# A change to a kernel

A Trainium2 kernel in Tile for eight cores. Each change is traced through the code before it is run; then its result is given, and at the end why.

## The inputs

From the reference program:

~~~python
kernel_name = 'mk_adaln_d1_jaxref_r8_2eb056'
~~~

The reference program's inputs, by name, type and shape, before any split over the cores:

~~~text
L0_attn_x: bfloat16 [2, 1024, 128]
L0_attn_W_dq: bfloat16 [128, 32]
L0_attn_W_uq: bfloat16 [32, 128]
L0_attn_W_dkv: bfloat16 [128, 32]
L0_attn_W_uk: bfloat16 [32, 128]
L0_attn_W_uv: bfloat16 [32, 128]
L0_attn_W_o: bfloat16 [128, 128]
L0_ffn_Wr1: bfloat16 [128, 32]
L0_ffn_br1: bfloat16 [32]
L0_ffn_Wr2: bfloat16 [32, 8]
L0_ffn_br2: bfloat16 [8]
L0_ffn_Ws1: bfloat16 [128, 512]
L0_ffn_bs1: bfloat16 [512]
L0_ffn_Ws2: bfloat16 [512, 128]
L0_ffn_bs2: bfloat16 [128]
L0_ffn_We1: bfloat16 [8, 128, 512]
L0_ffn_be1: bfloat16 [8, 512]
L0_ffn_We2: bfloat16 [8, 512, 128]
L0_ffn_be2: bfloat16 [8, 128]
L0_c: bfloat16 [2, 128]
L0_wmod: bfloat16 [128, 768]
~~~

## The kernel

This version passes the check below.

~~~python
import concourse.bass as bass
from concourse import mybir
import ml_dtypes
import numpy as np
F32 = mybir.dt.float32
BF16 = mybir.dt.bfloat16
ALU = mybir.AluOpType
ACTF = mybir.ActivationFunctionType
AX = mybir.AxisListType
ENG = mybir.EngineType
RG = [list(range(8))]
NEG = -1.0e30
S_LEN = 1024
NT = 8
NWARM = 0
T2 = 128
ORDER = [3, 7, 6, 5, 4, 2, 1, 0]
PIECES = [[3, 5, 6, 7], [0, 1, 2, 4]]
def runs(tiles):
    r = []
    for j, t in enumerate(tiles):
        if r and r[-1][1] + r[-1][2] == t:
            r[-1][2] += 1
        else:
            r.append([j, t, 1])
    return r
def input_shard_spec():
    cols = (None, ("core_b", "hbm"))
    return {
        "L0_attn_x": ("core_a", None, None),
        "L0_c": ("core_a", None),
        "L0_attn_W_uq": cols,
        "L0_attn_W_uk": cols,
        "L0_attn_W_uv": cols,
    }
def bc(ap, shape):
    return ap.to_broadcast(shape)
def kernel(tc, ins, outs):
    nc = tc.nc
    out = outs[0][:]
    ins = {k: v[:] for k, v in ins.items()}
    pe, act, dve, pool = nc.tensor, nc.scalar, nc.vector, nc.gpsimd
    import contextlib
    with contextlib.ExitStack() as ctx:
        ctx.enter_context(tc.manual_schedule(engines={ENG.Activation, ENG.PE, ENG.DVE, ENG.SP}))
        sb = ctx.enter_context(tc.sbuf_pool(name="sb", bufs=1))
        wk = ctx.enter_context(tc.sbuf_pool(name="wk", bufs=2))
        ps_mx = ctx.enter_context(tc.psum_pool(name="ps_mx", bufs=2))
        ps_ex = ctx.enter_context(tc.psum_pool(name="ps_ex", bufs=4))
        def bank(shape, dt, name):
            return ps_ex.tile(shape, dt, name=name, tag="ex")
        x = ins["L0_attn_x"]
        xs = sb.tile([128, NT, 128], BF16, name="xs")
        xr = x[0].rearrange("(t p) c -> p t c", p=128)
        crow = sb.tile([1, 128], BF16, name="crow")
        wmod = sb.tile([128, 6, 128], BF16, name="wmod")
        wmr = ins["L0_wmod"].rearrange("k (s d) -> k s d", s=6)
        wd = sb.tile([128, 64], BF16, name="wd")
        wu = sb.tile([32, 96], BF16, name="wu")
        for i, n in enumerate(("uq", "uk", "uv")):
            nc.gpsimd.dma_start(out=wu[:, 32 * i:32 * i + 32], in_=ins["L0_attn_W_" + n])
        nc.sync.dma_start(out=crow[:], in_=ins["L0_c"])
        nc.sync.dma_start(out=xs[:, 0:4, :], in_=xr[:, 0:4, :])
        nc.sync.dma_start(out=wd[:, 0:32], in_=ins["L0_attn_W_dq"])
        nc.sync.dma_start(out=wd[:, 32:64], in_=ins["L0_attn_W_dkv"])
        nc.sync.dma_start(out=wmod[:, 0:2, :], in_=wmr[:, 0:2, :])
        nc.sync.dma_start(out=xs[:, 4:8, :], in_=xr[:, 4:8, :])
        ftab = np.zeros((8, 128, 6), dtype=np.float32)
        for r in range(8):
            ftab[r, :, r // 4] = 1.0
            ftab[r, :, 2 + r % 4] = 1.0
        fd = nc.inline_tensor(ftab, name="c_flags")
        eye = np.eye(128, dtype=np.float32)
        mq = np.where(np.tril(np.ones((128, 128))) > 0, 0.0, NEG).astype(np.float32)
        cd = nc.inline_tensor(np.concatenate([eye, mq, mq.T], axis=1).astype(ml_dtypes.bfloat16), name="c_masks")
        masks = sb.tile([128, 3, 128], BF16, name="masks")
        nc.scalar.dma_start(out=masks[:], in_=cd[:].rearrange("p (a b) -> p a b", a=3))
        identb = masks[:, 0, :]
        maskq = masks[:, 1, :]
        maskt = masks[:, 2, :]
        identf = sb.tile([128, 128], F32, name="identf")
        wmask = sb.tile([128, 896], BF16, name="wmask")
        pool.memset(wmask[:, 0:384], 0.0)
        pool.memset(wmask[:, 512:896], 0.0)
        pool.tensor_copy(wmask[:, 384:512], maskq)
        wmaskt = sb.tile([128, 896], BF16, name="wmaskt")
        pool.memset(wmaskt[:, 0:384], 0.0)
        pool.memset(wmaskt[:, 512:896], 0.0)
        pool.tensor_copy(wmaskt[:, 384:512], maskt)
        cent = sb.tile([128, 128], F32, name="cent")
        wz = sb.tile([128, 512], BF16, name="wz")
        dve.memset(wz[:], 0.0)
        dm = ps_mx.tile([128, 2, 512], F32, name="dm", tag="mx")
        qps = ps_mx.tile([128, 2, 512], F32, name="qps", tag="mx")
        def warm(n):
            for _ in range(n):
                pe.matmul(dm[:, 0, :], lhsT=wz[:, 0:128], rhs=wz[:], start=True, stop=True)
        warm(4)
        act.preload_act_table(ACTF.Exp)
        ones1 = sb.tile([1, 1], BF16, name="ones1")
        dve.memset(ones1[:], 1.0)
        mhalf = sb.tile([128, NT], F32, name="mhalf")
        pool.memset(mhalf[:], -0.5)
        econst = sb.tile([128, 8], F32, name="econst")
        pool.memset(econst[:], 2.718281828459045)
        Qc = sb.tile([128, NT, 4, 32], BF16, name="Qc")
        Kc = sb.tile([128, NT, 4, 32], BF16, name="Kc")
        Vt = sb.tile([128, NT, 4, 32], BF16, name="Vt")
        dve.memset(Qc[:, :, :, 24:32], 0.0)
        dve.memset(Kc[:, :, :, 25:32], 0.0)
        dve.memset(Kc[:, :, :, 24:25], 1.0)
        pool.memset(Vt[:, :, :, 9:32], 0.0)
        pool.memset(Vt[:, :, :, 8:9], 1.0)
        cps = bank([128, 512], F32, "cps")
        pe.matmul(cps[:, 0:1], lhsT=crow[:], rhs=ones1[:], start=True, stop=True)
        warm(2)
        th = sb.tile([128, 1], F32, name="th")
        act.activation(th[:], cps[:, 0:1], ACTF.Tanh, scale=0.5)
        scu = sb.tile([128, 1], F32, name="scu")
        dve.scalar_tensor_tensor(scu[:], th[:], 1.0, cps[:, 0:1], ALU.add, ALU.mult)
        sc = sb.tile([128, 1], F32, name="sc")
        dve.tensor_scalar(sc[:], scu[:], 0.5, None, ALU.mult)
        sch = sb.tile([128, 2], BF16, name="sch")
        dve.tensor_scalar(sch[:, 0:1], scu[:], 0.5, None, ALU.mult)
        dve.tensor_tensor(sch[:, 1:2], sc[:], sch[:, 0:1], ALU.subtract)
        xT = sb.tile([128, S_LEN], BF16, name="xT")
        qkv = sb.tile([128, NT, 96], F32, name="qkv")
        st = sb.tile([128, NT, 6], F32, name="st")
        rstd = [sb.tile([128, 4], F32, name=f"rstd{i}") for i in range(2)]
        dd = [sb.tile([128, 4], F32, name=f"dd{i}") for i in range(2)]
        d2 = [sb.tile([128, 4], F32, name=f"d2{i}") for i in range(2)]
        s2 = [sb.tile([128, 4], F32, name=f"s2{i}") for i in range(2)]
        ve = [sb.tile([128, 4], F32, name=f"ve{i}") for i in range(2)]
        KQT = sb.tile([128, 2, S_LEN], BF16, name="KQT")
        KT = KQT[:, 0, :]
        QT = KQT[:, 1, :]
        KTs = sb.tile([128, S_LEN], BF16, name="KTs")
        QTm = sb.tile([128, S_LEN], BF16, name="QTm")
        def stats_a(ts):
            for t in ts:
                dve.bn_stats(st[:, t, :], xs[:, t, :])
        def stats_b(hf):
            stats_c(hf)
            stats_d(hf)
        def stats_c(hf):
            hs = slice(4 * hf, 4 * hf + 4)
            dve.tensor_tensor(dd[hf][:], st[:, hs, 1], st[:, hs, 4], ALU.subtract)
            dve.scalar_tensor_tensor(s2[hf][:], st[:, hs, 2], 128e-5, st[:, hs, 5], ALU.add, ALU.add)
        def stats_d(hf):
            dve.scalar_tensor_tensor(d2[hf][:], dd[hf][:], 0.25, dd[hf][:], ALU.mult, ALU.mult)
            dve.scalar_tensor_tensor(ve[hf][:], s2[hf][:], 1.0 / 128, d2[hf][:], ALU.mult, ALU.add)
            pool.tensor_tensor(rstd[hf][:], ve[hf][:], mhalf[:, 0:4], ALU.pow)
        def xtrans(hf):
            cs = slice(512 * hf, 512 * hf + 512)
            xps = bank([128, 4, 128], BF16, "xps")
            for j in range(4):
                pe.transpose(xps[:, j, :], xs[:, 4 * hf + j, :], identb)
            act.copy(xT[:, cs], xps[:].rearrange("p a b -> p (a b)"))
        dve.tensor_scalar(cent[:], identb, -1.0 / 128, None, ALU.add)
        stats_a(range(0, 4))
        stats_b(0)
        wps = bank([32, 256], BF16, "wps")
        pe.transpose(wps[:, 0:128], wd[:, 0:32], identb)
        pe.transpose(wps[:, 128:256], wd[:, 32:64], identb)
        wdt = sb.tile([32, 256], BF16, name="wdt")
        act.copy(wdt[:], wps[:])
        mps = bank([128, 512], F32, "mps")
        for i, seg in enumerate((1, 0)):
            pe.matmul(mps[:, i:i + 1], lhsT=wmod[:, seg, :], rhs=sch[:, 0:1], start=True, stop=False)
            pe.matmul(mps[:, i:i + 1], lhsT=wmod[:, seg, :], rhs=sch[:, 1:2], start=False, stop=True)
        ca1 = sb.tile([128, 1], F32, name="ca1")
        act.activation(ca1[:], mps[:, 0:1], ACTF.Copy, bias=1.0)
        sa1 = sb.tile([128, 1], F32, name="sa1")
        act.copy(sa1[:], mps[:, 1:2])
        weff_ps = bank([128, 512], F32, "weff_ps")
        pe.matmul(weff_ps[:, 0:32], lhsT=wdt[:, 0:128], rhs=wu[:, 0:32], start=True, stop=True)
        pe.matmul(weff_ps[:, 32:96], lhsT=wdt[:, 128:256], rhs=wu[:, 32:96], start=True, stop=True)
        wp = sb.tile([128, 96], F32, name="wp")
        xtrans(0)
        dve.tensor_scalar(wp[:], weff_ps[:, 0:96], ca1[:], None, ALU.mult)
        weff = sb.tile([128, 96], F32, name="weff")
        w2ps = bank([128, 512], F32, "w2ps")
        pe.matmul(w2ps[:, 0:96], lhsT=cent[:], rhs=wp[:], start=True, stop=True)
        wh = sb.tile([128, 96], BF16, name="wh")
        wl = sb.tile([128, 96], BF16, name="wl")
        act.copy(wh[:], w2ps[:, 0:96])
        act.copy(weff[:], weff_ps[:, 0:96])
        stats_a(range(4, 6))
        dve.tensor_tensor(wl[:], w2ps[:, 0:96], wh[:], ALU.subtract)
        stats_a(range(6, 8))
        xtrans(1)
        cst = sb.tile([128, 96], F32, name="cst")
        q4 = [qps[:, hf, :].rearrange("p (a b) -> p a b", a=4) for hf in range(2)]
        def qkv_mm(hf):
            for j in range(4):
                t = 4 * hf + j
                pe.matmul(q4[hf][:, j, 0:96], lhsT=xT[:, 128 * t:128 * t + 128], rhs=wh[:], start=True, stop=False)
                pe.matmul(q4[hf][:, j, 0:96], lhsT=xT[:, 128 * t:128 * t + 128], rhs=wl[:], start=False, stop=True)
        def qkv_ev(hf, c):
            hs = slice(4 * hf, 4 * hf + 4)
            w = c.stop - c.start
            dve.tensor_tensor(qkv[:, hs, c], q4[hf][:, :, c], bc(rstd[hf][:].unsqueeze(2), [128, 4, w]), ALU.mult)
        qf = [sb.tile([128, 4, 32], F32, name=f"qf{hf}") for hf in range(2)]
        def heads(ap):
            return ap.rearrange("p t (h d) -> p t h d", h=4)
        def k_split(hf):
            hs = slice(4 * hf, 4 * hf + 4)
            kin = heads(qkv[:, hs, 32:64])
            dve.tensor_copy(Kc[:, hs, :, 0:8], kin)
            act.copy(Kc[:, hs, :, 16:24], kin)
            dve.tensor_tensor(Kc[:, hs, :, 8:16], kin, Kc[:, hs, :, 0:8], ALU.subtract)
        def q_split(hf, eng):
            hs = slice(4 * hf, 4 * hf + 4)
            qin = heads(qf[hf][:])
            eng.tensor_tensor(qf[hf][:], qkv[:, hs, 0:32], bc(cst[:, 0:32].unsqueeze(1), [128, 4, 32]), ALU.add)
            eng.tensor_copy(Qc[:, hs, :, 0:8], qin)
            act.copy(Qc[:, hs, :, 8:16], qin)
            eng.tensor_tensor(Qc[:, hs, :, 16:24], qin, Qc[:, hs, :, 0:8], ALU.subtract)
        def act_ev(hf, c):
            for j in range(4):
                act.activation(qkv[:, 4 * hf + j, c], q4[hf][:, j, c], ACTF.Copy, scale=rstd[hf][:, j:j + 1])
        def split_v(hf):
            hs = slice(4 * hf, 4 * hf + 4)
            vf = sb.tile([128, 4, 32], F32, name=f"vf{hf}")
            pool.tensor_tensor(vf[:], qkv[:, hs, 64:96], bc(cst[:, 64:96].unsqueeze(1), [128, 4, 32]), ALU.add)
            pool.tensor_copy(Vt[:, hs, :, 0:8], heads(vf[:]))
        def ktrans(hf, i):
            cs = slice(512 * hf, 512 * hf + 512)
            src = (Kc, Qc)[i]
            tps = bank([128, 512], BF16, "ktps")
            for j in range(4):
                pe.transpose(tps[:, 128 * j:128 * j + 128],
                             src[:, 4 * hf + j, :, :].rearrange("p h d -> p (h d)"), identb)
            if i == 0:
                act.copy(KQT[:, i, cs], tps[:])
                for p in range(2):
                    nc.sync.dma_start(out=KTs[64 * p:64 * p + 64, cs], in_=KQT[64 - 64 * p:128 - 64 * p, 0, cs])
            elif hf:
                act.copy(KQT[:, i, cs], tps[:])
            else:
                dve.tensor_copy(KQT[:, i, cs], tps[:])
        CQ, CK, CV = slice(0, 32), slice(32, 64), slice(64, 96)
        qkv_mm(0)
        cops = bank([128, 512], F32, "cops")
        pe.matmul(cops[:, 0:96], lhsT=bc(sa1[:], [128, 128]), rhs=weff[:], start=True, stop=True)
        act.copy(cst[:], cops[:, 0:96])
        stats_c(1)
        qkv_ev(0, CK)
        qkv_ev(0, CQ)
        qkv_mm(1)
        k_split(0)
        stats_d(1)
        q_split(0, dve)
        warm(2)
        ktrans(0, 0)
        ktrans(0, 1)
        act_ev(1, slice(0, 96))
        q_split(1, pool)
        dve.tensor_copy(identf[:], identb)
        w1 = sb.tile([128, 9, 512], BF16, name="w1")
        w2 = sb.tile([128, 9, 4, 128], BF16, name="w2")
        nc.sync.dma_start(out=wmod[:, 2:6, :], in_=wmr[:, 2:6, :])
        wo = sb.tile([128, 128], BF16, name="wo")
        nc.sync.dma_start(out=wo[:], in_=ins["L0_attn_W_o"])
        pid = nc.sync.partition_id()
        flags = sb.tile([128, 6], F32, name="flags")
        nc.sync.dma_start(out=flags[:], in_=fd[bass.ds(pid, 1), :, :].rearrange("o p f -> (o p) f"))
        b1 = sb.tile([128, 128], BF16, name="b1")
        b2 = sb.tile([9, 128], BF16, name="b2")
        wr1 = sb.tile([128, 32], BF16, name="wr1")
        wr2 = sb.tile([33, 8], BF16, name="wr2")
        br1r = sb.tile([1, 32], BF16, name="br1r")
        FI = sb.tile([128, 6, 128], BF16, name="FI")
        dve.memset(b1[64:96, :], 0.0)
        r1s = [sb.tile([33, T2], BF16, name=f"r1_{i}") for i in range(2)]
        Gs = [sb.tile([T2, 9], BF16, name=f"G_{i}") for i in range(2)]
        for i in range(2):
            pool.memset(r1s[i][32:33, :], 1.0)
            pool.memset(Gs[i][:, 8:9], 1.0)
        iota8 = sb.tile([128, 8], F32, name="iota8")
        pool.iota(iota8[:], pattern=[[1, 8]], base=0, channel_multiplier=0,
                  allow_small_or_imprecise_dtypes=True)
        sbT = sb.tile([128, 1], F32, name="sbT")
        cbT = sb.tile([128, 1], F32, name="cbT")
        gs = sb.tile([128, 2, 128], F32, name="gs")
        gab = sb.tile([128, 2, 128], F32, name="gab")
        wob = sb.tile([128, 128], BF16, name="wob")
        br1 = sb.tile([32, 1], F32, name="br1")
        gbt = gab[:, 1, :]
        rgb = sb.tile([128, 128], F32, name="rgb")
        def clampg(dst, src, nm, shape):
            hi = wk.tile(shape, F32, name="hi" + nm, tag="ghi")
            lo = wk.tile(shape, F32, name="lo" + nm, tag="glo")
            sg = wk.tile(shape, F32, name="sg" + nm, tag="gsg")
            pool.tensor_scalar(hi[:], src, 0.25, None, ALU.max)
            pool.tensor_scalar(lo[:], src, -0.25, None, ALU.min)
            pool.tensor_scalar(sg[:], src, 0.0, None, ALU.is_ge)
            pool.tensor_tensor(hi[:], hi[:], lo[:], ALU.subtract)
            pool.tensor_tensor(hi[:], hi[:], sg[:], ALU.mult)
            pool.tensor_tensor(dst, hi[:], lo[:], ALU.add)
        def mod():
            gaps = bank([128, 512], F32, "gaps")
            for i, seg in enumerate((2, 5)):
                o = slice(128 * i, 128 * i + 128)
                for k in range(2):
                    pe.matmul(gaps[:, o], lhsT=bc(sch[:, k:k + 1], [128, 128]), rhs=wmod[:, seg, :],
                              start=(k == 0), stop=(k == 1))
            for i, seg in enumerate((3, 4)):
                for k in range(2):
                    pe.matmul(gaps[:, 256 + i:257 + i], lhsT=wmod[:, seg, :], rhs=sch[:, k:k + 1],
                              start=(k == 0), stop=(k == 1))
            pe.matmul(gaps[0:32, 260:261], lhsT=br1r[:], rhs=ones1[:], start=True, stop=True)
            act.copy(gs[:].rearrange("p b c -> p (b c)"), gaps[:, 0:256])
            act.copy(sbT[:], gaps[:, 256:257])
            act.activation(cbT[:], gaps[:, 257:258], ACTF.Copy, bias=1.0)
            act.copy(br1[:], gaps[0:32, 260:261])
            clampg(gab[:], gs[:], "a", [128, 2, 128])
            pool.tensor_tensor(wob[:], gab[:, 0, :], wo[:], ALU.mult)
        pm = sb.tile([128, NT, 2, 4], F32, name="pm")
        def chunks(qt):
            n = 128 * (qt + 1)
            return [(0, n)] if n <= 512 else [(0, 512), (512, n)]
        class MUnit:
            def __init__(self, qt, p, a, b):
                self.qt, self.p, self.a, self.b = qt, p, a, b
                self.last = b == 128 * (qt + 1)
            def masks(self):
                self.mx = ps_mx.tile([128, 2, 512], F32, name="mx", tag="mx")
                n = self.b - self.a
                w = 512
                pe.matmul(self.mx[:, 0, 0:w], lhsT=identb, rhs=wmask[:, 512 - n:512 - n + w] if self.last else wz[:],
                          start=True, stop=False, skip_group_check=True)
                if self.last:
                    for j in (1,):
                        pe.matmul(self.mx[:, j, self.b - 128 - self.a:self.b - self.a], lhsT=identb, rhs=maskq,
                                  start=True, stop=False, skip_group_check=True)
            def scores(self):
                qt, a, b, mx = self.qt, self.a, self.b, self.mx
                h0 = 2 * self.p
                for j in range(2):
                    hp = slice(32 * (h0 + j), 32 * (h0 + j) + 32)
                    pe.matmul(mx[:, j, 0:b - a], lhsT=QT[hp, 128 * qt:128 * qt + 128], rhs=KT[hp, a:b],
                              start=not self.last and j > 0, stop=True, skip_group_check=True,
                              tile_position=(32 * (h0 + j), 0))
                if a == 0 and self.last:
                    dve.tensor_reduce(Qc[:, qt, h0:h0 + 2, 24:25], mx[:, :, 0:b], AX.X, ALU.max, negate=True)
                else:
                    dve.tensor_reduce(pm[:, qt, a // 512, h0:h0 + 2], mx[:, :, 0:b - a], AX.X, ALU.max)
                    if a:
                        dve.tensor_reduce(Qc[:, qt, h0:h0 + 2, 24:25],
                                          pm[:, qt, :, h0:h0 + 2].rearrange("p s h -> p h s"), AX.X, ALU.max,
                                          negate=True)
        def fin(qt, p):
            q0 = 128 * qt
            rows = slice(64 - 64 * p, 128 - 64 * p)
            tps = bank([128, 512], F32, "ftps")
            pe.matmul(tps[rows, 0:128], lhsT=Qc[:, qt, 2 * p:2 * p + 2, :].rearrange("p h d -> p (h d)"), rhs=identb,
                      start=True, stop=True, tile_position=(0, 64 - 64 * p))
            act.copy(QTm[rows, q0:q0 + 128], tps[rows, 0:128])
        pts = {}
        tail = [False]
        class EUnit:
            def __init__(self, qt, p, a, b):
                self.qt, self.p, self.a, self.b = qt, p, a, b
                self.ks = list(range(a // 128, b // 128))
                self.last = b == 128 * (qt + 1)
            def masks(self):
                used = self.b - self.a
                if tail[0] and self.qt != 1:
                    self.ex2 = ps_mx.tile([128, 2, 512], F32, name="ex2", tag="mx")
                    self.exs = [self.ex2[:, 0, :], self.ex2[:, 1, :]]
                else:
                    self.ex2 = None
                    self.exs = [bank([128, 512], F32, "ex") for _ in range(2)]
                n = used if tail[0] else 512
                pe.matmul(self.exs[0][:, 0:n], lhsT=identb,
                          rhs=wmaskt[:, 512 - used:512 - used + n] if self.last else wz[:, 0:n],
                          start=True, stop=False, skip_group_check=True)
                if self.last:
                    for j in (1,):
                        pe.matmul(self.exs[j][:, used - 128:used], lhsT=identb, rhs=maskt, start=True,
                                  stop=False, skip_group_check=True)
            def scores(self):
                q0 = 128 * self.qt
                h0 = 2 * self.p
                for i, k in enumerate(self.ks):
                    for j in range(2):
                        g = (h0 + j + 2) % 4
                        hs_ = slice(32 * g, 32 * g + 32)
                        pe.matmul(self.exs[j][:, 128 * i:128 * i + 128], lhsT=KTs[hs_, 128 * k:128 * k + 128],
                                  rhs=QTm[hs_, q0:q0 + 128], start=(i == 0 and not self.last and j > 0), stop=True,
                                  skip_group_check=True, tile_position=(32 * g, 0))
            def exps(self):
                used = self.b - self.a
                h0 = 2 * self.p
                if self.ex2 is not None:
                    pt2 = wk.tile([128, 2, 512], BF16, name="pt2", tag="pt2", bufs=6)
                    act.activation(pt2[:, :, 0:used], self.ex2[:, :, 0:used], ACTF.Exp, scale=float(8 ** -0.5))
                    for j in range(2):
                        for i, k in enumerate(self.ks):
                            pts[self.qt, h0 + j, k] = pt2[:, j, 128 * i:128 * i + 128]
                    return
                for j in range(2):
                    pt = wk.tile([128, 512], BF16, name="pt", tag="pt", bufs=28)
                    act.activation(pt[:, 0:used], self.exs[j][:, 0:used], ACTF.Exp, scale=float(8 ** -0.5))
                    for i, k in enumerate(self.ks):
                        pts[self.qt, h0 + j, k] = pt[:, 128 * i:128 * i + 128]
        def piece_of(qt):
            for pi, tl in enumerate(PIECES):
                if qt in tl:
                    return pi, tl.index(qt)
        accs = {}
        snds = {}
        def fill(d, n):
            for _ in range(n):
                pe.matmul(d[:], lhsT=wz[:, 0:128], rhs=wz[:], start=True, stop=True)
        def pv(qt):
            abank = bank([128, 512], F32, "accT")
            accT = abank[:, 0:128]
            for k in range(qt + 1):
                for h in range(4):
                    pe.matmul(accT[32 * h:32 * h + 32, :], lhsT=Vt[:, k, h, :], rhs=pts[qt, h, k],
                              start=(k == 0), stop=(k == qt), skip_group_check=True, tile_position=(0, 32 * h))
            accs[qt] = wk.tile([128, 128], F32, name="accs", tag="accs", bufs=3)
            if tail[0]:
                dve.tensor_copy(accs[qt][:], accT)
            else:
                act.copy(accs[qt][:], accT)
        def norm(qt):
            pi, j = piece_of(qt)
            if pi not in snds:
                snds[pi] = sb.tile([128, 8, 4, 8], BF16, name=f"snd{pi}")
            nbank = bank([128, 512], F32, "nrm")
            nrm = nbank[:, 0:36]
            selr = identf[:].rearrange("p (h d) -> p h d", h=4)[:, :, 0:9]
            pe.matmul(nrm, lhsT=accs[qt][:], rhs=selr, start=True, stop=True)
            nv = nrm.rearrange("p (h d) -> p h d", h=4)
            rc = wk.tile([128, 4], F32, name="rc", tag="rc")
            dve.reciprocal(rc[:], nv[:, :, 8])
            dve.tensor_tensor(snds[pi][:, j:8:4, :, :], bc(nv[:, :, 0:8].unsqueeze(1), [128, 2, 4, 8]),
                              bc(rc[:].unsqueeze(1).unsqueeze(3), [128, 2, 4, 8]), ALU.mult)
        def norm_first(nt):
            if 1 not in snds:
                snds[1] = sb.tile([128, 8, 4, 8], BF16, name="snd1")
            nbank = bank([128, 512], F32, "nrm")
            selr = identf[:].rearrange("p (h d) -> p h d", h=4)[:, :, 0:9]
            for j in range(nt):
                pe.matmul(nbank[:, 36 * j:36 * j + 36], lhsT=accs[PIECES[1][j]][:], rhs=selr, start=True, stop=True,
                          skip_group_check=True)
            nv = nbank[:, 0:36 * nt].rearrange("p (t h d) -> p t h d", t=nt, h=4)
            rc = wk.tile([128, nt, 4], F32, name="rcf", tag="rcf")
            dve.reciprocal(rc[:], nv[:, :, :, 8])
            for g in range(2):
                dve.tensor_tensor(snds[1][:, 4 * g:4 * g + nt, :, :], nv[:, :, :, 0:8],
                                  bc(rc[:].unsqueeze(3), [128, nt, 4, 8]), ALU.mult)
        rcvs = {}
        def send(pi):
            rcv = sb.tile([128, 8, 32], BF16, name=f"rcv{pi}")
            with tc.collective(replica_groups=RG, shared_outs=[rcv[:]], sems=1) as cc:
                n = cc.remote_dma_broadcast_einops(rcv[:], snds[pi][:].rearrange("p s h d -> p s (h d)"),
                                                   remote_sem=cc.sems[0], rearrange="R p S f -> S p R f")
                cc.wait_inc(cc.sems[0], n, acquire=[rcv[:]])
            rcvs[pi] = rcv
        class Piece:
            pass
        def post_stages(pi):
            P = Piece()
            P.pi = pi
            def s0():
                atp = bank([128, T2], F32, "atp")
                for g in range(2):
                    pe.matmul(atp[:], lhsT=rcvs[pi][:, 4 * g:4 * g + 4, :].rearrange("p r f -> p (r f)"),
                              rhs=FI[:, g, :], start=(g == 0), stop=(g == 1))
                att_t = wk.tile([128, T2], BF16, name="att_t", tag="att_t")
                dve.tensor_copy(att_t[:], atp[:])
                P.att_t = att_t
            def s1():
                yps = bank([T2, 128], F32, "yps")
                for j, t in enumerate(PIECES[pi]):
                    pe.matmul(yps[:], lhsT=FI[:, 2 + j, :], rhs=xs[:, t, :], start=(j == 0), stop=False)
                pe.matmul(yps[:], lhsT=P.att_t[:], rhs=wob[:], start=False, stop=True)
                st2 = wk.tile([T2, 6], F32, name="st2", tag="st2")
                dve.bn_stats(st2[:], yps[:])
                mv = wk.tile([T2, 2], F32, name="mv", tag="mv")
                dve.bn_aggr(mv[:], st2[:])
                ve2 = wk.tile([T2, 1], F32, name="ve2", tag="ve2")
                dve.tensor_scalar(ve2[:], mv[:, 1:2], 1e-5, None, ALU.add)
                P.x1 = sb.tile([T2, 128], F32, name=f"x1_{pi}")
                act.copy(P.x1[:], yps[:])
                rs2 = wk.tile([T2, 1], F32, name="rs2", tag="rs2")
                pool.tensor_tensor(rs2[:], ve2[:], mhalf[0:T2, 0:1], ALU.pow)
                P.yps, P.mv, P.rs2 = yps, mv, rs2
            def s1b():
                yps, mv, rs2 = P.yps, P.mv, P.rs2
                xn = wk.tile([T2, 128], F32, name="xn", tag="xn")
                P.xg = sb.tile([T2, 128], F32, name=f"xg_{pi}")
                pool.tensor_tensor(P.xg[:], P.x1[:], rgb[:], ALU.mult)
                dve.tensor_scalar(xn[:], yps[:], mv[:, 0:1], rs2[:], ALU.subtract, ALU.mult)
                P.xn = xn
            def s2():
                htp = bank([128, T2], F32, "htp")
                pe.transpose(htp[:], P.xn[:], identf[0:T2, 0:T2])
                P.hT = wk.tile([128, T2], BF16, name="hT", tag="hT")
                dve.tensor_scalar(P.hT[:], htp[:], cbT[:], sbT[:], ALU.mult, ALU.add)
            def r0():
                rps = bank([32, T2], F32, "rps")
                pe.matmul(rps[:], lhsT=wr1[:], rhs=P.hT[:], start=True, stop=True)
                dve.tensor_scalar(r1s[pi][0:32, :], rps[:], br1[:], 0.0, ALU.add, ALU.max)
            def r1_():
                lps = bank([T2, 8], F32, "lps")
                pe.matmul(lps[:], lhsT=r1s[pi][:], rhs=wr2[:], start=True, stop=True)
                g8 = wk.tile([T2, 8], F32, name="g8", tag="g8")
                i8 = wk.tile([T2, 8], mybir.dt.uint32, name="i8", tag="i8")
                lg = wk.tile([T2, 8], F32, name="lg", tag="lg")
                dve.tensor_copy(lg[:], lps[:])
                dve.max_with_indices(g8[:], i8[:], lg[:])
                nb = wk.tile([T2, 1], F32, name="nb", tag="nb")
                dve.tensor_scalar(nb[:], g8[:, 0:1], -0.5, None, ALU.mult)
                P.t8 = wk.tile([T2, 8], F32, name="t8", tag="t8")
                act.activation(P.t8[:], g8[:], ACTF.Tanh, bias=nb[:], scale=0.5)
                i8f = wk.tile([T2, 2], F32, name="i8f", tag="i8f")
                dve.tensor_copy(i8f[:], i8[:, 0:2])
                oh = wk.tile([T2, 2, 8], F32, name="oh", tag="oh")
                for k in range(2):
                    dve.tensor_scalar(oh[:, k, :], iota8[0:T2, :], i8f[:, k:k + 1], 0.5, ALU.is_equal, ALU.mult)
                P.op = wk.tile([T2, 8], F32, name="op", tag="op")
                P.om = wk.tile([T2, 8], F32, name="om", tag="om")
                dve.tensor_tensor(P.op[:], oh[:, 0, :], oh[:, 1, :], ALU.add)
                dve.tensor_tensor(P.om[:], oh[:, 1, :], oh[:, 0, :], ALU.subtract)
            def r2():
                den = wk.tile([T2, 8], F32, name="den", tag="den")
                dve.tensor_scalar(den[:], P.t8[:], -1.0, 1.0, ALU.mult, ALU.add)
                rden = wk.tile([T2, 8], F32, name="rden", tag="rden")
                dve.reciprocal(rden[:], den[:])
                ge = wk.tile([T2, 8], F32, name="ge", tag="ge")
                dve.scalar_tensor_tensor(ge[:], P.t8[:], 1.0, rden[:], ALU.add, ALU.mult)
                gz = wk.tile([T2, 1], F32, name="gz", tag="gz")
                dve.reduce_sum(gz[:], ge[:], AX.X)
                gr = wk.tile([T2, 1], F32, name="gr", tag="gr")
                dve.reciprocal(gr[:], gz[:])
                gd = wk.tile([T2, 1], F32, name="gd", tag="gd")
                dve.scalar_tensor_tensor(gd[:], ge[:, 1:2], ge[:, 0:1], gr[:], ALU.subtract, ALU.mult)
                P.tw = wk.tile([T2, 1], F32, name="tw", tag="tw")
                act.activation(P.tw[:], gd[:], ACTF.Tanh, scale=0.25)
            def r3():
                P.wgt = wk.tile([T2, 8], F32, name="wgt", tag="wgt")
                dve.scalar_tensor_tensor(P.wgt[:], P.om[:], P.tw[:], P.op[:], ALU.mult, ALU.add)
                dve.tensor_copy(Gs[pi][:, 0:8], P.wgt[:])
            def r4():
                gtp = bank([9, T2], BF16, "gtp")
                pe.transpose(gtp[:], Gs[pi][:], identb[0:T2, 0:T2])
                P.GT = wk.tile([9, T2], BF16, name="GT", tag="GT")
                dve.tensor_copy(P.GT[:], gtp[:])
            return P, [s0, s1, s1b, s2, r0, r1_, r2, r3, r4]
        order = [0, 1, 2, 3, 4, 5, 6, 7, 8]
        def ffn_stages(P):
            pairs = [order[g:g + 2] for g in range(0, 9, 2)]
            hold = {}
            oph = {}
            hpss = {}
            def upb(gi):
                es = pairs[gi]
                hps = ps_mx.tile([128, 2, 512], F32, name="hps", tag="mx")
                for i, e in enumerate(es):
                    g, r = (2, 64) if e == 8 else (i, 32 * i + 4 * e)
                    gp = slice(32 * g, 32 * g + 32)
                    pe.matmul(hps[:, i, :].rearrange("p (j t) -> p j t", j=4), lhsT=b1[gp, :],
                              rhs=bc(identb[gp, r:r + 4].unsqueeze(2), [32, 4, T2]), start=True, stop=False,
                              skip_group_check=True, tile_position=(32 * g, 0))
                hpss[gi] = hps
            def up(gi):
                es = pairs[gi]
                if gi not in hpss:
                    upb(gi)
                hps = hpss[gi]
                for i, e in enumerate(es):
                    for j in range(4):
                        pe.matmul(hps[:, i, j * T2:j * T2 + T2], lhsT=w1[:, e, 128 * j:128 * j + 128], rhs=P.hT[:],
                                  start=False, stop=True, skip_group_check=True)
                a = wk.tile([128, 2, 512], BF16, name="aT", tag="aT", bufs=3)
                act.activation(a[:, 0:len(es), 0:4 * T2], hps[:, 0:len(es), 0:4 * T2], ACTF.Silu)
                hold[gi] = a
            def down(gi):
                es = pairs[gi]
                a = hold[gi]
                ops = bank([T2, 2, 128], F32, "ops")
                for i, e in enumerate(es):
                    for j in range(4):
                        pe.matmul(ops[:, i, :], lhsT=a[:, i, j * T2:j * T2 + T2], rhs=w2[:, e, j, :],
                                  start=(j == 0), stop=(j == 3 and e != 8))
                    if e == 8:
                        pe.matmul(ops[:, i, :], lhsT=P.GT[:], rhs=b2[:], start=False, stop=True)
                oph[gi] = ops
            def accum(gi):
                es = pairs[gi]
                ops = oph[gi]
                if gi == 0:
                    P.acc = sb.tile([T2, 128], F32, name=f"facc{P.pi}")
                for i, e in enumerate(es):
                    if e == 0:
                        dve.scalar_tensor_tensor(P.acc[:], ops[:, i, :], P.wgt[:, e:e + 1], P.xg[:], ALU.mult,
                                                 ALU.add)
                    elif e == 8:
                        P.osh = ops[:, i, :]
                    else:
                        dve.scalar_tensor_tensor(P.acc[:], ops[:, i, :], P.wgt[:, e:e + 1], P.acc[:], ALU.mult,
                                                 ALU.add)
            def done():
                pi = P.pi
                dve.tensor_tensor(P.acc[:], P.osh, P.acc[:], ALU.add)
                o = sb.tile([T2, 128], BF16, name=f"o{pi}")
                dve.tensor_tensor(o[:], P.acc[:], gbt, ALU.mult)
                og = sb.tile([T2, 8, 128], BF16, name=f"og{pi}")
                with tc.collective(replica_groups=RG, shared_outs=[og[:]], sems=1) as cc:
                    n = cc.remote_dma_broadcast_einops(og[:], o[:], remote_sem=cc.sems[0], repeat="R p f -> S p R f")
                    cc.wait_inc(cc.sems[0], n, acquire=[og[:]])
                for j, t0, n in runs(PIECES[pi]):
                    for b in range(2):
                        nc.sync.dma_start(
                            out=out[b, 128 * t0:128 * t0 + 128 * n, :].rearrange("(r p) c -> p r c", p=128),
                            in_=og[:, 4 * b + j:4 * b + j + n, :])
            return ([lambda gi=gi: up(gi) for gi in range(5)], [lambda gi=gi: down(gi) for gi in range(5)],
                    [lambda gi=gi: accum(gi) for gi in range(5)], [lambda gi=gi: upb(gi) for gi in range(5)], done)
        mlist = []
        for qt in ORDER:
            us = [MUnit(qt, p, a, b) for p in range(2) for a, b in chunks(qt)]
            mlist.extend([[u] for u in us] if qt > 1 else [us])
        ready, fins, todo = [], [], []
        left = {qt: 2 * len(chunks(qt)) for qt in ORDER}
        done_q = []
        cur = [0]
        PA, sA = post_stages(0)
        PB, sB = post_stages(1)
        def norm_q(qt):
            norm(qt)
            done_q.append(qt)
            for pi, tl in enumerate(PIECES):
                if qt in tl and all(t in done_q for t in tl):
                    send(pi)
        def flush_fins(i):
            while fins and fins[0][0] <= i:
                _, qt, p = fins.pop(0)
                fin(qt, p)
                ready.extend(EUnit(qt, p, a, b) for a, b in chunks(qt))
        def slot(i, mus):
            cur[0] = i
            if not mus:
                tail[0] = True
                flush_fins(i)
            eus = [ready.pop(0)] if ready else []
            if eus and ready and eus[0].qt <= 1 and tail[0]:
                eus.append(ready.pop(0))
            for mu in mus:
                mu.masks()
            for eu in eus:
                eu.masks()
            for mu in mus:
                mu.scores()
            for eu in eus:
                eu.scores()
            flush_fins(i - 2)
            for mu in mus:
                if mu.last:
                    fins.append((i, mu.qt, mu.p))
            for eu in eus:
                eu.exps()
            due = [f for d, f in todo if d <= i]
            todo[:] = [(d, f) for d, f in todo if d > i]
            for f in due:
                f()
            for qt in {eu.qt: 0 for eu in eus}:
                left[qt] -= sum(eu.qt == qt for eu in eus)
                if left[qt] == 0:
                    todo.append((i + 1, lambda qt=qt: pv(qt)))
                    todo.append((i + 2, lambda qt=qt: norm_q(qt)))
        def load_weights():
            nc.sync.dma_start(out=b1[0:32, :], in_=ins["L0_ffn_be1"].rearrange("e (j i) -> (e j) i", i=128))
            nc.sync.dma_start(out=b1[32:64, :], in_=ins["L0_ffn_be1"].rearrange("e (j i) -> (e j) i", i=128))
            nc.sync.dma_start(out=b1[64:68, :], in_=ins["L0_ffn_bs1"].rearrange("(j i) -> j i", i=128))
            nc.sync.dma_start(out=b2[0:8, :], in_=ins["L0_ffn_be2"])
            nc.sync.dma_start(out=b2[8:9, :], in_=ins["L0_ffn_bs2"].unsqueeze(0))
            nc.sync.dma_start(out=wr1[:], in_=ins["L0_ffn_Wr1"])
            nc.sync.dma_start(out=wr2[0:32, :], in_=ins["L0_ffn_Wr2"])
            nc.sync.dma_start(out=wr2[32:33, :], in_=ins["L0_ffn_br2"].unsqueeze(0))
            nc.sync.dma_start(out=br1r[:], in_=ins["L0_ffn_br1"].unsqueeze(0))
            nc.sync.dma_start(out=w1[:, 8, :], in_=ins["L0_ffn_Ws1"])
            nc.sync.dma_start(out=w2[:, 8, :, :], in_=ins["L0_ffn_Ws2"].rearrange("(j p) c -> p j c", p=128))
            for e0 in (0, 4):
                nc.sync.dma_start(out=w1[:, e0:e0 + 4, :], in_=ins["L0_ffn_We1"][e0:e0 + 4].rearrange("e c i -> c e i"))
                for e in range(e0, e0 + 4):
                    nc.sync.dma_start(out=w2[:, e, :, :],
                                      in_=ins["L0_ffn_We2"][e].rearrange("(j p) c -> p j c", p=128))
        def half_a():
            k_split(1)
        def half_b():
            ktrans(1, 1)
            ktrans(1, 0)
            act_ev(0, CV)
            split_v(0)
            split_v(1)
            for i in range(6):
                pool.tensor_scalar(FI[:, i, :], identb, flags[:, i:i + 1], None, ALU.mult)
            load_weights()
        for i, mu in enumerate(mlist):
            slot(i, mu)
            if i == 0:
                half_a()
            if i == 1:
                fin(*fins.pop(0)[1:])
                ready.extend(EUnit(3, 0, a, b) for a, b in chunks(3))
                dmx = bank([128, 512], F32, "dmx")
                for _ in range(4):
                    pe.matmul(dmx[:], lhsT=wz[:, 0:128], rhs=wz[:], start=True, stop=True)
                half_b()
            if i == 12:
                mod()
            if i == 16:
                dve.reciprocal(rgb[:], gbt)
        tail[0] = True
        late = [f for f in fins if f[1] <= 1]
        fins[:] = [f for f in fins if f[1] > 1]
        assert len(late) == 4
        flush_fins(len(mlist))
        def eu_all(eu):
            eu.masks()
            eu.scores()
            eu.exps()
        el = {qt: [e for e in ready if e.qt == qt] for qt in ORDER}
        uA, dA, cA, bA, finA = ffn_stages(PA)
        uB, dB, cB, bB, finB = ffn_stages(PB)
        a0, a1, a1b, a2, ar0, ar1, ar2, ar3, ar4 = sA
        b0, b1_, b1b, b2_, br0, br1_, br2, br3, br4 = sB
        def fin01():
            tps = bank([128, 512], F32, "ftps")
            for qt in range(2):
                for r in range(2):
                    rows = slice(64 - 64 * r, 128 - 64 * r)
                    pe.matmul(tps[rows, 128 * qt:128 * qt + 128],
                              lhsT=Qc[:, qt, 2 * r:2 * r + 2, :].rearrange("p h d -> p (h d)"), rhs=identb,
                              start=True, stop=True, tile_position=(0, 64 - 64 * r), skip_group_check=True)
            dve.tensor_copy(QTm[:, 0:256], tps[:, 0:256])
            for _, qt, p in late:
                el[qt].extend(EUnit(qt, p, a, b) for a, b in chunks(qt))
        def E(qt):
            for e in el[qt]:
                eu_all(e)
        def filler(n):
            d = bank([128, 512], F32, "fill")
            fill(d, n)
        lead = [f for _, f in todo] if not el[4] else [lambda: pv(4), lambda: norm_q(4)]
        seq = [lambda: E(4), lambda: E(2), fin01, a0, lambda: E(1), lambda: E(0),
               lambda: act.preload_act_table(ACTF.Silu), lead[0], a1, lambda: pv(2), lambda: filler(2), lead[1],
               lambda: pv(1), lambda: pv(0), a1b, lambda: filler(1), bA[0], a2, lambda: norm_first(3), lambda: send(1),
               ar0, uA[0], ar1, uA[1], ar2, dA[0], b0, ar3, cA[0], uA[2], b1_, dA[1], cA[1], uA[3], ar4, b1b, dA[2],
               cA[2], uA[4], b2_, br0, dA[3], cA[3], uB[0], br1_, dA[4], br2, cA[4], uB[1], br3, finA, dB[0], cB[0],
               uB[2], br4, dB[1], cB[1], uB[3], dB[2], cB[2], uB[4], dB[3], cB[3], dB[4], cB[4], finB]
        for f in seq:
            f()
~~~

## The check

Each version is built for the chip and then run in the instruction-level simulator with its race detector on. The run must end, and the outputs must be finite and agree with the reference within bounds. A version can fail by a data race, a semaphore race, a deadlock, NaN or inf, wrong values, a read of memory that it has not written, or a refusal by the build. The simulator fills memory that was never written with NaN and refuses most reads of bytes that still belong to an earlier tile. Tile gives a tile its slot at its first write; tiles of one tag take their slots in the order in which the code first writes them, while other ready work may be reordered; a deadlock over slots is found when the kernel is built.

## Change 1, to the kernel above

~~~diff
--- before.py
+++ after.py
@@ -12,7 +12,7 @@
 NEG = -1.0e30
 S_LEN = 1024
 NT = 8
-NWARM = 0
+PE_BIAS = (0,)
 T2 = 128
 ORDER = [3, 7, 6, 5, 4, 2, 1, 0]
 PIECES = [[3, 5, 6, 7], [0, 1, 2, 4]]
@@ -280,6 +280,7 @@
         iota8 = sb.tile([128, 8], F32, name="iota8")
         pool.iota(iota8[:], pattern=[[1, 8]], base=0, channel_multiplier=0,
                   allow_small_or_imprecise_dtypes=True)
+        b1T = sb.tile([128, 36], F32, name="b1T")
         sbT = sb.tile([128, 1], F32, name="sbT")
         cbT = sb.tile([128, 1], F32, name="cbT")
         gs = sb.tile([128, 2, 128], F32, name="gs")
@@ -310,6 +311,10 @@
                     pe.matmul(gaps[:, 256 + i:257 + i], lhsT=wmod[:, seg, :], rhs=sch[:, k:k + 1],
                               start=(k == 0), stop=(k == 1))
             pe.matmul(gaps[0:32, 260:261], lhsT=br1r[:], rhs=ones1[:], start=True, stop=True)
+            pe.matmul(gaps[:, 264:296], lhsT=b1[0:32, :], rhs=identb[0:32, 0:32], start=True, stop=True)
+            pe.matmul(gaps[:, 296:300], lhsT=b1[64:96, :], rhs=identb[64:96, 64:68], start=True, stop=True,
+                      tile_position=(64, 0))
+            act.copy(b1T[:], gaps[:, 264:300])
             act.copy(gs[:].rearrange("p b c -> p (b c)"), gaps[:, 0:256])
             act.copy(sbT[:], gaps[:, 256:257])
             act.activation(cbT[:], gaps[:, 257:258], ACTF.Copy, bias=1.0)
@@ -560,6 +565,9 @@
             hpss = {}
             def upb(gi):
                 es = pairs[gi]
+                if gi not in PE_BIAS:
+                    hpss[gi] = ps_mx.tile([128, 2, 512], F32, name="hps", tag="mx")
+                    return
                 hps = ps_mx.tile([128, 2, 512], F32, name="hps", tag="mx")
                 for i, e in enumerate(es):
                     g, r = (2, 64) if e == 8 else (i, 32 * i + 4 * e)
@@ -576,8 +584,15 @@
                 for i, e in enumerate(es):
                     for j in range(4):
                         pe.matmul(hps[:, i, j * T2:j * T2 + T2], lhsT=w1[:, e, 128 * j:128 * j + 128], rhs=P.hT[:],
-                                  start=False, stop=True, skip_group_check=True)
+                                  start=(j == 0 and gi not in PE_BIAS), stop=True, skip_group_check=True)
                 a = wk.tile([128, 2, 512], BF16, name="aT", tag="aT", bufs=3)
+                if gi not in PE_BIAS:
+                    for i, e in enumerate(es):
+                        for j in range(4):
+                            act.activation(a[:, i, j * T2:j * T2 + T2], hps[:, i, j * T2:j * T2 + T2], ACTF.Silu,
+                                           bias=b1T[:, 4 * e + j:4 * e + j + 1])
+                    hold[gi] = a
+                    return
                 act.activation(a[:, 0:len(es), 0:4 * T2], hps[:, 0:len(es), 0:4 * T2], ACTF.Silu)
                 hold[gi] = a
             def down(gi):
~~~

### Trace

1. The hunks, in order.
 - `NWARM = 0` becomes `PE_BIAS = (0,)`.
 - New `b1T`, [128, 36] F32 in `sb`, 144 bytes per partition.
 - `mod()` gains two matmuls into `gaps` (tag `ex`, one bank), columns 264:296 and 296:300, and one ACT copy to `b1T`.
 - `upb` for gi 1 to 4 only makes the `hps` tile (tag `mx`) and returns.
 - `up` sets start at j == 0 for those gi and runs one Silu per 128 columns with a bias from `b1T`.

2. Name check. Is `NWARM` read anywhere? The warm-up calls are `warm(4)` and `warm(2)` with literals, and no line reads `NWARM`. `PE_BIAS` is a module tuple read in `upb` and `up`; both names resolve.

3. Shapes and values of the first new matmul. `lhsT=b1[0:32, :]` has K = 32, M = 128; `rhs=identb[0:32, 0:32]` has N = 32. Output [m, n] is b1[n, m]. `b1[0:32, :]` is loaded with "e (j i) -> (e j) i", so row 4e+j holds be1[e, 128j : 128j+128]. Thus `b1T` column 4e+j is the bias over the hidden index that sits on output partitions in `up`, for e = 0..7. Both operands are BF16, as in the old bias matmul, so no precision is lost in the transposition.

4. The second. `b1[64:96, :]` against `identb[64:96, 64:68]` gives b1[64+n, m], n = 0..3, in columns 296:300. After the copy of 264:300 these are `b1T` columns 32:36, which is 4*8+j. Values agree with `bias=b1T[:, 4 * e + j:4 * e + j + 1]` for e = 8.

5. Who writes those bytes first? `load_weights()` runs in `half_b` at slot 1 and `mod()` at slot 12. Rows 0:32 are fully written by one DMA (8 experts times 4 rows). Rows 64:96 are zeroed by `dve.memset(b1[64:96, :], 0.0)` and rows 64:68 then loaded, so rows 68:96 hold zeros rather than NaN. `identb` comes from the masks DMA. All 36 columns of `gaps` that ACT reads are written on 128 partitions. Closed.

6. Could waiting on b1 in slot 12 hang PE? The b1 loads are queued ahead of the `br1r` load on SP, and `mod()` already reads `br1r`. No SP load between waits on a later PE instruction. No cycle follows.

7. Accumulation bits in `gaps`. Every earlier group there has its last matmul (k == 1, or the single br1r matmul) before the new ones. start=True on column 264 clears bits of the bank but not data, and nothing accumulates afterwards. The old columns keep their sums.

8. Row tiles in `gaps`. The first new matmul reads K = 32 at partitions 0:32, hence row tile 0. The second carries `tile_position=(64, 0)`, hence row tile 64, also 32 rows. Both have M = 128, so both write all four quadrants, and both write the same 2 KiB bank of `gaps`. They are neighbours on PE with nothing in between. Does queue order protect them? The Trainium skill's PSUM page says different row tiles may not access one PSUM bank at the same time, that the ISA does not prevent it and that software must synchronise them; two such writes of one tiling mode to one bank × quadrant raise a collision, at four or more fp32 columns per matmul. Here the widths are 32 and 4. The TensorE page adds that matmuls in distinct row groups run concurrently, starting about 4 ns apart. Start and completion order therefore do not keep the two writes apart.

9. Does any line order them? Each depends on b1 and masks, which are ready long before. They write disjoint columns, and both are on PE, so Tile gives queue order only, which does not suffice across row tiles. The ACT copy waits for both and separates nothing between them. Compare the passing lines: `MUnit.scores` puts row tile 32*(h0+j) into bank j, `EUnit.scores` does so with `self.exs[j]`, and old `upb` uses `hps[:, i, :]` with g = i. Each of those puts one row tile in each bank. The suspicion stands.

10. The br1r matmul before it has K = 1 at row 0, the same row group as the first new one; it cannot run beside that one. Against the row-64 matmul it shares quadrant 0 of the bank, with one matmul between, a weaker case of the same fault.

11. `upb` and `up` for gi = 1: the tile is made without a write and takes its slot at the first w1 matmul. In `up`, for i = 0, j = 0 has start=True: bits of bank 0 clear, columns 0:128 written. j = 1, 2, 3 find clear bits and overwrite. i = 1 does the same in its own bank. Last trip, gi = 4: es = [8], only bank 0 is written, and the activation loop reads i = 0 only. For gi = 0 the start expression is False and the bias matmul still seeds the bank.

12. ACT operands: `b1T` is a [128, 1] F32 pointer bias, legal, and Silu(x + bias) equals the earlier result. `aT` is written fully for the columns `down` reads. Slots: `mx` tiles are first written in unchanged order, `ex` count is unchanged, and `b1T` is small in SBUF.

13. Weighing. Values, slots and memory coverage hold. The one fault met is in `mod()`, before any FFN stage: two adjacent matmuls of row tiles 0 and 64 share a bank and all quadrants with nothing ordering their writes. The forecast is a PSUM conflict reported as a race; the remaining doubt is whether the detector counts concurrent row tiles within the PE queue.

Verdict before the run: it fails with a data race (chance of passing: 35 in 100).

### Result

The version failed with a data race.

~~~text
concourse.bass_interp.WorkerRaceCondition: Worker process crashed during simulation: 1 (exit code 1), 2 (exit code 1), 3 (exit code 1), 4 (exit code 1), 5 (exit code 1), 6 (exit code 1), 7 (exit code 1), 8 (exit code 1)
Worker 1 raised bass_rust.PsumBankConflict: PSUM bank conflict (core 0): PE WRITE(gaps_692) and the earlier PE WRITE(gaps_692) both use PSUM bank 6, partitions 0-31, and nothing orders them: the earlier instruction is PE instruction #514 and engine PE is only synchronized with PE instructions through #470. PSUM collision: two Tensor Engine matmuls from different row tiles (stationary operands at SBUF partitions 0 and 64, tiling mode 32x128) write the same PSUM bank quadrant (partitions 0-127 and 0-127) without ordering. The PE array runs different row tiles of one tiling mode concurrently; on  [cut]
Prior Instruction I-702 :  PE Matmult out=[dt.float32@gaps_692_set+264:[[512, 128], [1, 32]]] in=[dt.bfloat16@masks_122_set:[[384, 32], [1, 32]], dt.bfloat16@b1_309_set:[[128, 32], [1, 128]]] start_tensor_calc=True stop_tensor_calc=True tile_size=(32, 128) tile_position=(0, 0) ldweights=False  layer=timed_kernel
Current Instruction I-703 :  PE Matmult out=[dt.float32@gaps_692_set+296:[[512, 128], [1, 4]]] in=[dt.bfloat16@masks_122_set+24640:[[384, 32], [1, 4]], dt.bfloat16@b1_309_set+8192:[[128, 32], [1, 128]]] start_tensor_calc=True stop_tensor_calc=True tile_size=(32, 128) tile_position=(64, 0) ldweights=False  update:S[PE_88]+=11 layer=timed_kernel
Prior Instruction Traceback:
File "kernel.py", line 731, in kernel
mod()
File "kernel.py", line 314, in mod
pe.matmul(gaps[:, 264:296], lhsT=b1[0:32, :], rhs=identb[0:32, 0:32], start=True, stop=True)
~~~

## Trying a fix

Steps 8 and 9 found this fault. I-702 writes `gaps` from offset 264 out of row tile 0, and I-703 from offset 296 out of row tile 64. Both are 32x128 tiles in bank 6, with PE synchronized only through #470.

~~~diff
--- before.py
+++ after.py
@@ -313,6 +313,5 @@
             pe.matmul(gaps[0:32, 260:261], lhsT=br1r[:], rhs=ones1[:], start=True, stop=True)
             pe.matmul(gaps[:, 264:296], lhsT=b1[0:32, :], rhs=identb[0:32, 0:32], start=True, stop=True)
-            pe.matmul(gaps[:, 296:300], lhsT=b1[64:96, :], rhs=identb[64:96, 64:68], start=True, stop=True,
-                      tile_position=(64, 0))
+            pe.matmul(gaps[:, 296:300], lhsT=b1[0:96, :], rhs=identb[0:96, 64:68], start=True, stop=True)
             act.copy(b1T[:], gaps[:, 264:300])
             act.copy(gs[:].rearrange("p b c -> p (b c)"), gaps[:, 0:256])
~~~

With K = 96 from partition 0, the second matmul covers the row group of the first, so no disjoint row tile remains. `identb[0:96, 64:68]` selects only rows 64:68, so the values stay. Rows 32:64 of `b1` are loaded before `br1r`, and 64:96 are zeroed first, so no NaN enters. No slot is added. The small doubt is an FFN fault hidden so far, in the biased Silu or the start flags. Chance of passing: 88 in 100.

The patched version passed the check.

The run confirms that the widened contraction removes the reported conflict and that the outputs stay within bounds; the patched version was not run on a chip. The patch cures the fault, since no matmul with a row tile of 64 writes `gaps` any more. It leaves the rest of the change in place.

## Why change 1 failed

The deciding rule stands in the PSUM page of the Trainium skill: different row tiles of one tiling mode may not write one bank and quadrant at once, and software must order them. Before the change the only matmul of `gaps` narrower than 128 rows was the br1r one, at row 0, so no row-64 tile met another there. A chip would be harmed too: that page reports error 1004 for such writes at four or more fp32 columns.

The trace in hindsight. The forecast before the first run was right, by the real cause. Steps 8 and 9 decided it. Step 9 is loose on two details: `EUnit.scores` puts row tile 32*((h0 + j + 2) % 4), not 32*(h0 + j), into `self.exs[j]`, and old `upb` takes g = 2 for e = 8; one row tile in each bank still holds. Step 10's "a weaker case of the same fault" is a guess: the br1r matmul has K = 1 and M = 32, its tiling mode is not printed, the rule concerns tiles of one mode, and the message names only I-702 and I-703. The patched version keeps the br1r matmul but has no row-64 matmul in `gaps`, so that pair is gone. The result settles step 13's doubt: the detector does count row tiles within the PE queue. The pass also supports, in the simulator, steps 6, 7, 11 and 12, and the values and coverage of `b1T` in steps 3 to 5, though with the second contraction widened from 32 to 96 rows.

To carry over. When matmuls from different row tiles write one PSUM bank, check that no two row tiles of one tiling mode write the same quadrant of it with nothing to order them; disjoint columns and PE queue order do not separate them.
